# A change to a kernel

A Trainium2 kernel in raw Bass. Each change is traced through the code before it is run; then its result is given, and at the end why.

## The inputs

From the reference program:

~~~python
kernel_name = 'mk_conv_seq_d4_conv_nchw512_r2_53d69e'
~~~

The reference program's inputs, by name, type and shape:

~~~text
x: float32 [8, 256, 32, 32]
L0_conv_concepts: float32 [128, 32]
L0_conv_w_theta: float32 [32, 256]
L0_conv_w_phi: float32 [32, 256]
L0_conv_w_g: float32 [32, 256]
L0_conv_w_o: float32 [256, 32]
L0_conv_gamma_sa: float32 []
L0_conv_gamma_moca: float32 []
L1_conv_conv_w: float32 [10, 256]
L1_conv_conv_b: float32 [10]
L1_conv_lin1_w: float32 [40, 10]
L1_conv_lin2_w: float32 [10, 40]
L1_conv_gamma: float32 [1]
L2_conv_gn_scale: float32 [256]
L2_conv_gn_bias: float32 [256]
L2_conv_w_qkv: float32 [768, 256]
L2_conv_b_qkv: float32 [768]
L2_conv_w_proj: float32 [256, 256]
L2_conv_b_proj: float32 [256]
L3_conv_norm_w: float32 [256]
L3_conv_norm_b: float32 [256]
L3_conv_qkv_w: float32 [768, 256]
L3_conv_qkv_b: float32 [768]
L3_conv_proj_w: float32 [256, 256]
L3_conv_proj_b: float32 [256]
~~~

## The kernel

This version passes the check below. Parts that the changes do not touch are left out, as marked.

~~~python
from contextlib import ExitStack
import concourse.bass as bass
from concourse import mybir
B, C, N, P = 8, 256, 1024, 128
CT = C // P
HALF = 512
MT = N // P
D = 32
H = P // D
K = 10
STEPS = 2 * MT
EXPS = H * STEPS
SLOTS = 7
TILES_HALF = MT // 2
# ... lines 15 to 24 left out
P_COLS = CT * C
W3_COLS = CT * 3 * C
PAIRS = 8
TOK = 8
QUARTER = N // 4
UNITS = 8
POOL_HEADS = 7
FRONT_UNITS = ((0,), (1,), (2,), (3,), (4,), (5, 6), (7,), ())
class Tally:
    def __init__(self):
        self.k = 0
    def add(self, n=1):
        self.k += n
        return self.k
    def now(self):
        return self.k
class Ring:
    def __init__(self):
        self.free, self.step = list(range(SLOTS)), []
    def place(self):
        if self.step:
            return self.step.pop(0)
        self.free.append(self.free.pop(0))
        return self.free[-1]
    def skip(self, n):
        for _ in range(n):
# ... lines 51 to 58 stand in the diff
            if not self.free:
                self.free.append(held.pop(0))
            self.step.append(self.free.pop(0))
            return self.step[-1]
        for _ in range(H):
            held.append(take())
        for job in jobs:
            for n in range(places(job, single)):
                slot = take()
                held.insert(2 * n + 1 if job[0] == "max" else len(held), slot)
        self.free += held
def places(job, single):
    if job[0] == "v":
        return 2 if single else 1
    return {"max": 2, "late": 2, "stats": 0, "negate": 0, "apply": 0, "reread": 0, "concepts": 4, "softmax": 0, "turn": 4,
            "classes": 2, "norms": 2, "pool": 0, "regate": 0, "write": 4}.get(job[0], 1)
def wait(eng, sem, value):
    if value > 0:
        eng.wait_ge(sem, value)
QK_ORDER = ((1, 0), (0, 0), (1, 1), (0, 1))
def maxima(half):
    return [("max", half, n) for n in range(4 * TILES_HALF)]
# ... lines 81 to 83 left out
    for half in range(2):
# ... lines 85 to 119 left out
ENTRY = ([(1, ("apply",))] + list(zip((2, 3, 5, 7, 8, 10, 11, 12), (("front", _n) for _n in range(UNITS))))
         + [(MT + 1, ("stats", 0, 2)), (MT + 3, ("stats", 1, 2)), (MT + 5, ("gn", 0, 2)), (MT + 7, ("gn", 1, 2))])
def after_jobs():
    jobs = window_jobs(nxt=False, side=[(3, ("spread", -1))] + list(zip(AFTER_AT, AFTER)))
# ... lines 124 to 137 left out
def program(nc, x, w_l0, w_o, w_o_t, concepts, concepts_t, gammas, conv_w, conv_wt, conv_b, lin1_t, lin2_t,
# ... lines 139 to 144 left out
    with ctx:
        def sb(name, shape, dt=f32):
            return ctx.enter_context(nc.sbuf_tensor(name, shape, dt))
        def sem(name):
            return ctx.enter_context(nc.semaphore(name))
# ... lines 150 to 179 left out
        WP_ALL = WREG2[:, 0:P_COLS + CT]
        WP = WP_ALL[:, 0:P_COLS].rearrange("p (t c) -> p t c", t=CT)
        BP = WP_ALL[:, P_COLS:P_COLS + CT]
# ... lines 183 to 193 left out
        def exps(s, pair):
            return PR[:, (2 * s + pair) % 8, :]
# ... lines 196 to 226 left out
        WO = sb("WO", [P, H, C])
# ... lines 228 to 269 left out
        RING_SUM, RING_LAST = 6, 5
        FRONT = RB[:, 0, :]
        CP = [SUM[:, C * n:C * n + C].rearrange("p (r j g) -> p r j g", r=PAIRS, j=4) for n in range(2)]
# ... lines 273 to 277 left out
        SC = [WO[:, n, :].rearrange("p (r j g) -> p r j g", r=PAIRS, j=4) for n in range(2)]
# ... lines 279 to 287 left out
        ring_free = sem("ring_free")
# ... lines 289 to 296 left out
        half_kept = sem("half_kept")
# ... lines 298 to 305 left out
        x_out = sem("x_out")
        xin_in = sem("xin_in")
        xres_in = sem("xres_in")
        wqk_in = sem("wqk_in")
        wv_in = sem("wv_in")
        wp_in = sem("wp_in")
        gn_ready = sem("gn_ready")
        var_ready = sem("var_ready")
        pool_gn = sem("pool_gn")
        xn_ready = sem("xn_ready")
        y_ready = sem("y_ready")
        y_out = sem("y_out")
        w3_in = sem("w3_in")
        masks_in = sem("masks_in")
        masked = sem("masked")
        consts3 = sem("consts3")
        qk_full3 = sem("qk_full3")
        qk_kept3 = sem("qk_kept3")
        v_full3 = sem("v_full3")
        v_kept3 = sem("v_kept3")
        s_full3 = sem("s_full3")
        s_used3 = sem("s_used3")
# ... lines 328 to 334 stand in the diff
        o_ready3 = sem("o_ready3")
        tr_done3 = sem("tr_done3")
        ot_done3 = sem("ot_done3")
        block = ctx.enter_context(nc.Block())
        def iteration(i, window):
            u = 2 * i + 2
            last = isinstance(i, int) and i == B - 1
            first = isinstance(i, int) and i == 0
            window(u, 0, window_jobs(post=not first, gn=True, ahead=int(first), trail=not first), i)
            window(u + 1, 1, window_jobs(nxt=not last, ahead=0 if last else 2, side=ENTRY if last else ()), i)
        TILES = MT * B
        P_DMAS = PAIRS
        def tokens(n):
            i = n % MT
            first = QUARTER * (i % 4) + P * (i // 4)
            return slice(first, first + P)
        def super_tile(ap, st):
            return ap.rearrange("p (j u) -> p j u", u=QUARTER)[:, :, P * st:P * st + P]
        def xn3(b):
            return X[:, 0] if b % 2 else XN
        def quarters(ap):
            return ap.rearrange("p (j u) -> p j u", u=P)
        @block.sync
        def _(sp):
# ... lines 359 to 398 left out
                else:
                    wait(sp, y_ready, i)
                    load(out_d[i - 1], XRES, y_out)
                wait(sp, y_out, 16 * i)
                load(XRES, out_d[i], xres_in)
            for i in range(B):
                sp_iteration(i)
            def load_xres(b):
                for t in range(CT):
                    load(XRES3[b % 2][t], out_d[b, :, t], xres_in)
            def next_xin(b):
                if b == 1:
                    sp.wait_ge(xn_ready, CT * (B + 1))
                else:
                    sp.wait_ge(v_full3, MT * (b - 1))
                load(xn3(b), out_d[b], xin_in)
            def share(b, st):
                S = 2 * b + st
                sp.wait_ge(p_ready3, S + 1)
                if b > 0:
                    sp.wait_ge(pv_pool3, MT * (b - 1) + 4 * st + 4)
# ... lines 420 to 426 stand in the diff
                    load(out_d[b, :, t], XRES3[b % 2][t], y_out)
            next_xin(1)
            for b in range(B):
# ... lines 430 to 439 stand in the diff
                if b < B - 2:
                    next_xin(b + 2)
                share(b, 0)
                if b > 1:
                    sp.wait_ge(y_out, 16 * (B + CT * (b - 1)))
                    load_xres(b)
                share(b, 1)
                if b > 0:
                    store(b - 1)
            store(B - 1)
            sp.wait_ge(y_out, 16 * (B + CT * B))
        @block.tensor
        def _(pe):
            ring = Ring()
            drained, exped, kept = Tally(), Tally(), Tally()
            held, flipped, kept_qk = {}, {}, {}
            pe_need = Tally()
            mm = nc.tensor.matmul
            def fill(reader, tally, back):
                slot = ring.place()
                if slot in held:
                    wait(pe, *held[slot])
                held[slot] = (reader, tally.now() - back)
                return RING[slot]
            def fill_until(reader, value):
                slot = ring.place()
                if slot in held:
                    wait(pe, *held[slot])
                held[slot] = (reader, value)
                return RING[slot]
            def bank():
                drained.add()
                return fill(ring_free, drained, 0)
            def all_read():
                wait(pe, ring_free, drained.now())
# ... lines 475 to 482 left out
            def qk_l0(g, which, half):
                placed_l0(g, which, half)
                kept_qk[g, which, half] = drained.now()
# ... lines 486 to 492 left out
            def max_scores(u, par, half, n):
                keys, t, pair = n // (2 * TILES_HALF), n // 2 % TILES_HALF, n % 2
                if n % (2 * TILES_HALF) == 0:
                    wait(pe, ring_free, max(kept_qk[u, 0, half], kept_qk[u, 1, keys]))
                first = HALF * half + P * t
                for h in (2 * pair, 2 * pair + 1):
# ... lines 499 to 501 left out
            def flip(u, half):
# ... lines 503 to 506 left out
                flipped[half] = drained.now()
            def scores(u, par, s):
                half, mt = s // MT, s % MT
                if mt == 0:
                    wait(pe, ring_free, max(kept_qk[u, 0, half], kept_qk[u, 1, 0], kept_qk[u, 1, 1]))
# ... lines 512 to 527 left out
                if mt == 0:
                    wait(pe, ring_free, flipped[half])
# ... lines 530 to 533 left out
            def values(u, par, s):
                half, mt = s // MT, s % MT
                if mt == 0:
                    wait(pe, half_kept, 2 * (2 * u + half) - 1)
# ... lines 538 to 545 left out
            def sums(n):
                kept.add(2)
                dst = fill(half_kept, kept, 0)
# ... lines 549 to 567 left out
            def qk_product(u, which, half, batch, unit):
# ... lines 569 to 576 left out
                kept_qk[u, which, half] = drained.now()
            def group_sums(k, batch):
                dst = bank()
                wait(pe, gn_ready, 2 * batch + k + 1)
                mm(dst[:, 0:CT], GROUP, MV[:, :, 0] if k == 0 else S2[:, :],
                   start=True, stop=True).then_inc(ring_full, 1)
            def output_product(o, half, batch):
                dst = bank()
                if o == 0:
                    pe.wait_ge(wp_in, 16)
                    wait(pe, norm_done, 2 * (2 * batch + 4) - 1 + half)
                for t in range(CT):
                    last = mm(dst, WP[:, t, P * o:P * o + P], OH[t][half],
                              start=(t == 0), stop=(t == CT - 1))
                last.then_inc(ring_full, 1)
# ... lines 592 to 594 left out
            def front_qk(b, unit):
                which, pair = unit // 4, unit % 4
# ... lines 597 to 606 left out
                for h in (2 * pair, 2 * pair + 1):
# ... lines 608 to 618 left out
            def first_values(n):
                dst = (AV[:, :], FRONT)[n % 2]
                if n == 0:
                    pe.wait_ge(consts3, 1)
                    pe.wait_ge(half_kept, 2 * (2 * (2 * B + 2)) - 1)
# ... lines 624 to 631 left out
            def window(u, par, jobs, i):
                for s in range(STEPS):
                    ring.begin(jobs[s], i is None)
# ... lines 635 to 637 left out
                    for job in jobs[s][:len(jobs[s]) - len(behind)] + [("values",)] + behind:
# ... lines 639 to 665 left out
                        elif job[0] == "gn":
                            group_sums(job[1], i + job[2])
                        elif job[0] == "post":
                            output_product(*job[1:], i - 1)
# ... lines 670 to 758 left out
            def prepare(jobs):
                for job in jobs:
                    if job[0] == "gn":
                        group_sums(job[1], 0)
# ... lines 763 to 784 left out
            ring.reset()
# ... lines 786 to 795 left out
            ring.reset()
            for i in range(B):
                iteration(i, window)
            def scores3(b, st):
                pe.wait_ge(qk_kept3, 2 * UNITS * (b + 1))
                wait(pe, s_used3, 2 * b + st)
                for j in range(4):
                    mm(S4[:, j, :], MA[:, :], MB[:, :], start=True, stop=False, skip_group_check=True)
                for g in range(2 * PAIRS):
                    cg, pair = g % 2, g // 2
                    for j in range(4):
                        first = P * st + 2 * TOK * pair + TOK * cg
                        row = slice(D * j, D * j + D)
                        last = mm(S4[64 * cg:64 * cg + 64, j, 64 * pair:64 * pair + 64],
                                  QD[b % 2][row, first:first + TOK, :].rearrange("p t h -> p (t h)"),
                                  KD[b % 2][row, :, first:first + TOK],
                                  start=False, stop=True, skip_group_check=True)
                last.then_inc(s_full3, 1)
            def transpose3(n):
                pe.wait_ge(o_ready3, n + 1)
                wait(pe, ot_done3, n)
                pe.wait_ge(v_kept3, min(TILES, n + MT + 5))
                for t in range(CT):
                    last = nc.tensor.transpose(AV[:, P * t:P * t + P],
                                               O3[n % 2][:, P * t:P * t + P], IDENT)
                last.then_inc(tr_done3, 1)
            def project3(b, st, o):
                pe.wait_ge(ot_done3, MT * b + 4 * st + 4)
                dst = bank()
                for t in range(CT):
                    last = mm(quarters(dst), WP3[:, t, P * o:P * o + P], super_tile(OT[:, t, :], st),
                              start=(t == 0), stop=(t == CT - 1))
                last.then_inc(ring_full, 1)
            for reader, value in held.values():
                wait(pe, reader, value)
# ... lines 831 to 840 stand in the diff
                    if b < B - 1:
                        for unit in FRONT_UNITS[k]:
# ... lines 843 to 862 stand in the diff
        def _(act):
            cs = Tally()
            ring = Ring()
            def keep_values(u, par, half):
                wait(act, av_done, STEPS * u + MT * (half + 1))
                wait(act, norm_done, 2 * u + half)
                nc.scalar.activation(OH[par][half], AV[:, :], ACT.Copy).then_inc(half_kept, 1)
            def keep_sums(n):
                wait(act, half_done, n + 1)
                wait(act, norm_done, n)
                nc.scalar.activation(RC[:, :], RING[ring.place()], ACT.Copy).then_inc(half_kept, 1)
                wait(act, half_kept, 2 * n + 2)
                act.dma_start(R16[:, :],
                              RC[0:P:D, :].rearrange("h (p c) -> h p c", p=D)).then_inc(sums_in, 16)
            def return_inverse(n):
                wait(act, inverted, n + 1)
                act.dma_start(RC[0:P:D, :].rearrange("h (p c) -> h p c", p=D),
                              R16[:, :]).then_inc(inverse_in, 16)
            def apply3(batch):
                wait(act, pool_gn, 4 * (batch + 1))
                src = XIN if batch == B else xn3(batch - B)
                for t in range(CT):
                    nc.scalar.activation(xn3(batch - B)[:, t], src[:, t], ACT.Identity, bias=GB[:, t:t + 1],
                                         scale=GA[:, t:t + 1]).then_inc(xn_ready, 1)
            def keep_qk(b, unit, bank):
                which, pair = unit // 4, unit % 4
                act.wait_ge(qk_full3, UNITS * b + unit + 1)
                for h in (2 * pair, 2 * pair + 1):
# ... lines 891 to 905 left out
            def window(u, par, jobs, i):
                early = par == 1 and i is None
                for s in range(STEPS):
                    ring.begin(jobs[s], i is None)
# ... lines 910 to 913 left out
                    for h in range(H):
                        pair, one = h // 2, h % 2
                        wait(act, st_full, EXPS * u + H * s + h + 1)
                        if one == 0:
                            prior = s - 4
                            wait(act, av_done, STEPS * u + prior + 1)
                            if prior % MT in POOL_TILES:
                                wait(act, pool_used, 2 * POOL_SUMS * (2 * u + prior // MT)
                                     + 2 * max(POOL_TILES.index(prior % MT) - 1, 0) + pair + 1)
                            else:
                                wait(act, half_done, 2 * u + prior // MT + 1)
                        nc.scalar.activation(exps(s, pair)[:, HALF * one:HALF * one + HALF],
                                             RING[ring.place()], ACT.Exp,
                                             scale=1.0 if i is None else float(D) ** -0.5
                                             ).then_inc(exp_done, 1)
                    for job in jobs[s]:
                        if job[0] == "sums":
                            keep_sums(2 * u - 1 + s // MT)
                        elif job[0] == "front":
                            keep_qk(0, job[1], RING[ring.place()])
                        elif job[0] == "apply":
                            apply3(B)
                        else:
                            ring.skip(places(job, i is None))
# ... lines 938 to 947 left out
                    nc.scalar.activation(E[g], E[g], ACT.Exp).then_inc(act_done, 1)
                elif stage[0] == "norms":
                    act.wait_ge(cs_ready, cs.add())
                    nc.scalar.activation(NRM[g], NRM[g], ACT.Sqrt).then_inc(act_done, 1)
                elif stage[0] == "gates":
                    act.wait_ge(cs_ready, cs.add())
                    nc.scalar.activation(ZE[:, :], ZE[:, :], ACT.Sigmoid).then_inc(act_done, 1)
            act.wait_ge(cs_ready, cs.add())
            nc.scalar.activation(RWS[:, :], RW[:, :], ACT.Sqrt).then_inc(act_done, 1)
            window(0, 0, window_jobs(trail=False, single=True), None)
            window(1, 1, after_jobs(), None)
            keep_values(1, 1, 1)
            keep_sums(3)
            return_inverse(3)
            for stage in AFTER:
                after(1, stage)
            ring.reset()
            for i in range(B):
                iteration(i, window)
            def exp3(b, st):
                act.wait_ge(s_ready3, 2 * b + st + 1)
# ... lines 969 to 975 stand in the diff
                act.wait_ge(tr_done3, n + 1)
                nc.scalar.activation(OT[:, :, tokens(n)],
                                     AV[:, 0:C].rearrange("p (t q) -> p t q", t=CT),
                                     ACT.Copy).then_inc(ot_done3, 1)
            ring.only(RING_LAST)
            keep_values(2 * B + 1, 1, 1)
            keep_first(0, AV[:, :])
# ... lines 983 to 997 stand in the diff
                    if b < B - 1:
                        for unit in FRONT_UNITS[k]:
                            keep_qk(b + 1, unit, FRONT)
                    if 0 <= n < TILES:
# ... lines 1002 to 1007 stand in the diff
        def _(pool):
            gn = Tally()
            def norm_factors(batch, scale, bias):
                wait(pool, var_ready, batch + 1)
                def link(ins):
                    ins.then_inc(pool_gn, 1)
                    wait(pool, pool_gn, gn.add())
                link(nc.gpsimd.tensor_tensor(RSTD[:, :], VE[:, :], MHALF[:, :], ALU.pow))
                link(nc.gpsimd.tensor_tensor(GA[:, :], RSTD[:, :], scale, ALU.mult))
                link(nc.gpsimd.tensor_tensor(GT[:, :], MG[:, :], GA[:, :], ALU.mult))
                link(nc.gpsimd.tensor_tensor(GB[:, :], bias, GT[:, :], ALU.subtract))
            def norm_apply(batch):
                pool.wait_ge(wqk_in, 16)
                norm_factors(batch, GNS, GNB)
                for t in range(CT):
                    nc.gpsimd.tensor_scalar(XN[:, t], XIN[:, t], GA[:, t:t + 1], GB[:, t:t + 1],
                                            ALU.mult, ALU.add).then_inc(xn_ready, 1)
            def window(u, par, jobs, i):
                for s in range(STEPS):
                    half, mt = s // MT, s % MT
                    if mt in POOL_TILES[1:]:
                        rank = POOL_TILES.index(mt)
                        for pair in range(2):
                            wait(pool, exp_done, EXPS * u + H * s + 2 * pair + 2)
                            if rank == 1:
                                wait(pool, half_done, 2 * u + half)
                                so_far = exps(s - 1, pair)
                            else:
                                wait(pool, pool_used, 2 * POOL_SUMS * (2 * u + half) + 2 * (rank - 2)
                                           + pair + 1)
                                so_far = ACC[:, pair, :]
                            nc.gpsimd.tensor_tensor(ACC[:, pair, :], so_far, exps(s, pair),
                                                    ALU.add).then_inc(pool_used, 1)
                    if jobs and ("gn", 1, 1) in jobs[s]:
                        if i < B - 1:
                            norm_apply(i + 1)
                        else:
                            pool.wait_ge(w3_in, 16 * 2)
                            norm_factors(B, GNS3, GNB3)
            nc.gpsimd.memset(MHALF[:, :], -0.5)
            window(0, 0, None, None)
            window(1, 1, None, None)
            norm_apply(0)
            for i in range(B):
                iteration(i, window)
# ... lines 1053 to 1059 stand in the diff
                grid = [P, POOL_HEADS, D, NHEAD]
                nc.gpsimd.tensor_tensor(
                    PV[n % 2].rearrange("p (h d g) -> p h d g", h=NHEAD, d=D)[:, heads],
                    PTK[:, st, heads, j, :].unsqueeze(2).broadcast_to(grid),
                    VC[b % 2][i].rearrange("p (g d) -> p d g", d=D).unsqueeze(1).broadcast_to(grid),
                    ALU.mult).then_inc(pv_pool3, 1)
            norm_factors(B + 1, GNS3, GNB3)
            pool.wait_ge(av_done, STEPS * (2 * B + 2))
            for b in range(B + 1):
                for k in range(MT):
                    n = MT * b + k - 3
                    if b < B - 2 and k == (6 if b else 7):
                        norm_factors(B + b + 2, GNS3, GNB3)
                    if 0 <= n < TILES:
                        products(n)
        @block.vector
        def _(dve):
            ring = Ring()
            drained = Tally()
            steps = Tally()
            acts = Tally()
            def link(ins):
                ins.then_inc(dve_step, 1)
                dve.wait_ge(dve_step, steps.add())
            def bank():
                wait(dve, ring_full, drained.add())
                return RING[ring.place()]
            def own():
                dve.wait_ge(ring_free, drained.now())
            def split_qk(bias, which, half, par):
# ... lines 1090 to 1092 left out
                nc.vector.scalar_tensor_tensor(out=LO[par][:, which, cols], in0=src, scalar=bias,
                                               in1=HI[par][:, which, cols].bitcast(f32), op0=ALU.add,
                                               op1=ALU.subtract).then_inc(ring_free, 1)
            def keep_v(u, par, part, bias):
                src, n = bank(), 4
                wait(dve, av_done, STEPS * (u - 1))
                nc.vector.tensor_tensor(VT[par][:, n * part:n * part + n, :],
                                        src[:, 0:P * n].rearrange("p (m c) -> p m c", c=P),
                                        bias.unsqueeze(1).broadcast_to([P, n, P]),
                                        ALU.add).then_inc(ring_free, 1)
                own()
                dve.sem_inc(v_ready, 1)
            def keep_v_l0(u, part):
                nc.vector.tensor_copy(ENC[:, :], bank()).then_inc(ring_free, 1)
                keep_v(u, u, part, ZB[:, :])
            def row_max(half, n):
                keys, t, pair = n // (2 * TILES_HALF), n // 2 % TILES_HALF, n % 2
                for h in (2 * pair, 2 * pair + 1):
                    nc.vector.tensor_reduce(out=MX[:, h, t, keys:keys + 1], in_=bank(), op=ALU.max,
                                            axis=AX.X).then_inc(ring_free, 1)
# ... lines 1113 to 1116 left out
            def flip(half):
                src = bank()
                grid = [P, TILES_HALF, P]
                nc.vector.tensor_tensor(NMR[:, half, :].rearrange("p (t q) -> p t q", q=P),
                                        src[:, 0:P].unsqueeze(1).broadcast_to(grid),
                                        PICK.unsqueeze(2).broadcast_to(grid), ALU.mult).then_inc(ring_free, 1)
            def invert(n):
                wait(dve, half_kept, 2 * (n + 1))
                wait(dve, sums_in, 16 * (n + 1))
                nc.vector.reciprocal(R16[:, :], R16[:, :]).then_inc(inverted, 1)
            def normalise(par, half):
                nc.vector.tensor_tensor(OH[par][half], OH[par][half], bank(), ALU.mult).then_inc(ring_free, 1)
# ... lines 1129 to 1142 left out
            def group_stats(k, batch):
                src = bank()
                if k == 0:
                    mean, dev, square = src[:, 0:CT], src[:, CT:2 * CT], src[:, 2 * CT:3 * CT]
                    nc.vector.tensor_copy(MG[:, :], mean)
                    nc.vector.tensor_tensor(DEV[:, :], mean, MV[:, :, 0], ALU.subtract)
                    link(nc.vector.tensor_tensor(dev, mean, MV[:, :, 0], ALU.subtract))
                    link(nc.vector.tensor_tensor(square, dev, DEV[:, :], ALU.mult))
                    nc.vector.tensor_tensor(S2[:, :], square, MV[:, :, 1], ALU.add).then_inc(ring_free, 1)
                    own()
                    dve.sem_inc(gn_ready, 1)
                else:
                    nc.vector.tensor_scalar(VE[:, :], src[:, 0:CT], EPS, None, ALU.add).then_inc(ring_free, 1)
                    own()
                    dve.sem_inc(var_ready, 1)
            def residual(o, half, batch, bias):
                src = bank()
                cols = slice(HALF * half, HALF * half + HALF)
                if o == 0 and half == 0:
                    wait(dve, xres_in, 16 * (batch + 1))
                nc.vector.scalar_tensor_tensor(out=XRES[:, o, cols], in0=src, scalar=bias[:, o:o + 1],
                                               in1=XRES[:, o, cols], op0=ALU.add,
                                               op1=ALU.add).then_inc(ring_free, 1)
                if o == CT - 1 and half == 1:
                    own()
                    dve.sem_inc(y_ready, 1)
            def window(u, par, jobs, i):
                early = par == 1 and i is None
                for s in range(STEPS):
                    ring.begin(jobs[s], i is None)
                    ring.skip(H)
                    for job in jobs[s]:
                        if job[0] == "spread":
                            normalise(1 - par if job[1] else par, 1 if job[1] else 0)
                        elif job[0] in ("sums", "front", "apply"):
                            ring.skip(places(job, False))
# ... lines 1179 to 1193 left out
                        elif job[0] == "gn":
                            group_stats(job[1], i + job[2])
                        elif job[0] == "post":
                            residual(*job[1:], i - 1, BP)
                        else:
                            after(0, job)
                    if s == (2 if early else INVERT_AT) and ("sums",) in jobs[SUM_AT]:
                        invert(2 * u - 1)
                    if s == MT + INVERT_AT:
                        invert(2 * u)
# ... lines 1204 to 1206 left out
            def after(g, stage):
# ... lines 1208 to 1218 left out
                elif what == "encode":
                    nc.vector.tensor_copy(ENC[:, :], bank()).then_inc(ring_free, 1)
                elif what == "concepts":
                    for n in range(4):
                        src = bank().rearrange("p (j q) -> p j q", q=P)
                        link(nc.vector.tensor_reduce(out=CM4[:, n, :], in_=src, op=ALU.max, axis=AX.X))
                        nc.vector.tensor_tensor(E[g][:, H * n:H * n + H, :], src,
                                                CM4[:, n, :].unsqueeze(2).broadcast_to([P, H, P]),
                                                ALU.subtract).then_inc(ring_free, 1)
# ... lines 1228 to 1236 left out
                elif what == "turn":
                    for n in range(4):
                        nc.vector.tensor_copy(PT[g][:, :, P * n:P * n + P],
                                              bank().rearrange("p (j q) -> p j q", q=P)).then_inc(ring_free, 1)
                elif what == "mix":
                    nc.vector.tensor_scalar(LATC[g][:, HALF * half:HALF * half + HALF], bank(), GAM[:, 1:2], None,
                                            ALU.mult).then_inc(ring_free, 1)
                elif what == "classes":
                    for part in range(2):
# ... lines 1246 to 1248 left out
                        nc.vector.scalar_tensor_tensor(out=SQ[g][:, cols], in0=src, scalar=CB[:, :],
                                                       in1=OM[g][:, cols], op0=ALU.add,
                                                       op1=ALU.mult).then_inc(ring_free, 1)
                    own()
                    dve.sem_inc(pe_ready, 1)
                elif what == "norms":
                    for part in range(2):
                        nc.vector.tensor_copy(NRM[g][:, HALF * part:HALF * part + HALF],
                                              bank()).then_inc(ring_free, 1)
# ... lines 1258 to 1267 left out
                elif what == "hidden":
                    nc.vector.tensor_scalar(HID[:, :], bank()[0:4 * K, 0:H], 0.0, None,
                                            ALU.max).then_inc(ring_free, 1)
                elif what == "gates":
                    nc.vector.tensor_copy(ZE[:, :], bank()[:, 0:1]).then_inc(ring_free, 1)
# ... lines 1273 to 1279 left out
                elif what == "write":
                    t, part = stage[1] // 2, stage[1] % 2
                    for j in range(H):
                        xs = X[:, H * g + j, t, HALF * part:HALF * part + HALF]
                        nc.vector.tensor_tensor(xs, bank(), xs, ALU.add).then_inc(ring_free, 1)
# ... lines 1285 to 1287 left out
            def keep_weights():
                src = bank()
                nc.vector.tensor_scalar(GG[:, 0, :], src[:, 0:D], GAM[:, 0:1], None, ALU.mult)
                nc.vector.tensor_copy(GG[:, 1, :], src[:, D:2 * D]).then_inc(ring_free, 1)
            def prepare(jobs):
                for job in jobs:
                    if job[0] == "stats":
                        statistics(0)
                    elif job[0] == "gn":
                        group_stats(job[1], 0)
# ... lines 1298 to 1347 left out
            ring.reset()
            window(0, 0, window_jobs(trail=False, single=True), None)
            window(1, 1, after_jobs(), None)
            ring.skip(1)
            for stage in WRITES[:-1]:
                after(0, stage)
            invert(3)
# ... lines 1355 to 1360 left out
            ring.reset()
# ... lines 1362 to 1374 left out
                    nc.vector.memset(LB[TWO, 0:P].bitcast(f32), 1.0)
                    link(nc.vector.tensor_copy(LB[TWO, P:P + C], B3))
                    link(nc.vector.scalar_tensor_tensor(out=B3N, in0=LB[TWO, P:P + C].bitcast(f32),
                                                        scalar=IDENT[TWO, 3 * D + 1:3 * D + 2],
                                                        in1=B3N, op0=ALU.mult, op1=ALU.add))
                    link(nc.vector.tensor_scalar(LB[TWO, P:P + C], B3N, -1.0, None, ALU.mult))
                    dve.sem_inc(consts3, 1)
            def step(ins):
                ins.then_inc(dve_step, 1)
                return steps.add()
            def centre(b, st):
                S, rows = 2 * b + st, CP[st].rearrange("p r j g -> p (r j) g")
                dve.wait_ge(s_full3, S + 1)
                scored = nc.vector.tensor_reduce(
                    out=CP[st].rearrange("p r j g -> p j r g"),
                    in_=S4[:, :, :].rearrange("p j (r g t) -> p j r g t", r=PAIRS, g=NHEAD),
                    op=ALU.max, axis=AX.X)
                scored.then_inc(s_used3, 1)
                dve.wait_ge(s_used3, S + 1)
                link(nc.vector.tensor_reduce(out=M3[:, :], in_=rows, op=ALU.max, axis=AX.X))
                nc.vector.tensor_tensor(rows, rows, M3[:, :].unsqueeze(2).broadcast_to([P, 4 * PAIRS, NHEAD]),
                                        ALU.subtract).then_inc(s_ready3, 1)
# ... lines 1397 to 1403 stand in the diff
                                        R3[:, 1, :].unsqueeze(2).broadcast_to([P, 4 * PAIRS, NHEAD]),
                                        ALU.mult).then_inc(p_ready3, 1)
            def products(n):
                b, i = n // MT, n % MT
                st, j = i // 4, i % 4
                dve.wait_ge(p_kept3, 2 * b + st + 1)
                dve.wait_ge(v_kept3, n + 1)
                wait(dve, o_ready3, n - 1)
                heads = slice(POOL_HEADS, NHEAD)
                grid = [P, NHEAD - POOL_HEADS, D, NHEAD]
                nc.vector.tensor_tensor(
                    PV[n % 2].rearrange("p (h d g) -> p h d g", h=NHEAD, d=D)[:, heads],
                    CPV[st][:, :, j, :].unsqueeze(2).broadcast_to(grid),
                    VC[b % 2][i].rearrange("p (g d) -> p d g", d=D).unsqueeze(1).broadcast_to(grid),
                    ALU.mult).then_inc(pv_dve3, 1)
            def outputs(n):
                dve.wait_ge(pv_dve3, n + 1)
                dve.wait_ge(pv_pool3, n + 1)
                wait(dve, tr_done3, n - 1)
                nc.vector.tensor_reduce(out=O3[n % 2], in_=PV[n % 2].rearrange("p (c g) -> p c g", g=NHEAD),
                                        op=ALU.add, axis=AX.X).then_inc(o_ready3, 1)
            def residual3(b, st, o):
                src = bank()
                if st == 0 and o == 0:
                    dve.wait_ge(xres_in, 16 * (B + CT * max(b + 1, 2)))
                cols = super_tile(XRES3[b % 2][o], st)
                nc.vector.scalar_tensor_tensor(out=cols, in0=quarters(src), scalar=BP3[:, o:o + 1], in1=cols,
                                               op0=ALU.add, op1=ALU.add).then_inc(ring_free, 1)
                if st == 1 and o == CT - 1:
                    own()
                    dve.sem_inc(y_ready, 1)
# ... lines 1435 to 1441 stand in the diff
                for k in range(MT):
# ... lines 1443 to 1467 stand in the diff
    from concourse.bass_utils import run_bass_kernel_spmd
    a = {k: np.asarray(v) for k, v in inputs.items()}
    def column(v):
        return v.reshape(CT, P).T
    def rows(w):
        return w.T.reshape(CT, P, C).transpose(1, 0, 2)
    def heads(v):
        return np.tile(v.reshape(NHEAD, D).T, (4, 1))
    def packs(wq, wk, wv, wp, bq, bk, bv, bp, scale, bias):
        qk = np.stack([rows(wq).reshape(P, CT, 2, P), rows(wk).reshape(P, CT, 2, P)], axis=3)
        bqk = np.stack([column(bq), column(bk)], axis=2)
        return (np.concatenate([qk.reshape(P, -1), bqk.reshape(P, -1), column(scale), column(bias)], axis=1),
                np.concatenate([rows(wv).reshape(P, -1), np.broadcast_to(bv[None], (P, C))], axis=1),
                np.concatenate([rows(wp).reshape(P, -1), column(bp)], axis=1))
    w2 = a["L2_conv_w_qkv"].reshape(C // D, 3, D, C)
    b2 = a["L2_conv_b_qkv"].reshape(C // D, 3, D)
    p2 = packs(*(w2[:, n].reshape(C, C) for n in range(3)), a["L2_conv_w_proj"],
               *(b2[:, n].reshape(C) for n in range(3)), a["L2_conv_b_proj"],
               a["L2_conv_gn_scale"], a["L2_conv_gn_bias"])
    eye = np.eye(P)
    block = np.kron(np.eye(H), np.ones((D, D)))
# ... lines 1489 to 1529 left out
~~~

## The check

Each version is built for the chip and then run in the instruction-level simulator with its race detector on. The run must end, and the outputs must be finite and agree with the reference within bounds. A version can fail by a data race, a semaphore race, a deadlock, NaN or inf, wrong values, a read of memory that it has not written, or a refusal by the build. The simulator fills memory that was never written with NaN and refuses most reads of bytes that still belong to an earlier tile.

## Change 1, to the kernel above

~~~diff
--- before.py
+++ after.py
@@ -51,8 +51,8 @@
             self.place()
     def reset(self):
         self.free = list(range(SLOTS))
-    def only(self, slot):
-        self.free = [slot]
+    def only(self, *slots):
+        self.free = list(slots)
     def begin(self, jobs, single):
         held = []
         def take():
@@ -328,7 +328,7 @@
         s_ready3 = sem("s_ready3")
         e_done3 = sem("e_done3")
         p_ready3 = sem("p_ready3")
-        p_in3 = sem("p_in3")
+        p_in3 = [sem(f"p_in3{n}") for n in range(2)]
         pv_pool3 = sem("pv_pool3")
         pv_dve3 = sem("pv_dve3")
         p_kept3 = sem("p_kept3")
@@ -420,7 +420,7 @@
                     sp.wait_ge(p_kept3, 2 * (b - 1) + st + 1)
                 for pair in range(PAIRS):
                     load(PTK[2 * TOK * pair:2 * TOK * pair + 2 * TOK, st].rearrange("t h j g -> t (h j g)"),
-                         SC[st][:, pair].rearrange("p j g -> p (j g)"), p_in3)
+                         SC[st][:, pair].rearrange("p j g -> p (j g)"), p_in3[st])
             def store(b):
                 sp.wait_ge(y_ready, B + b + 1)
                 for t in range(CT):
@@ -430,10 +430,10 @@
                 if b == 0:
                     share(0, 0)
                     next_xin(2)
+                    share(0, 1)
                     sp.wait_ge(y_ready, B)
                     load_xres(1)
                     load(out_d[B - 1], XRES, y_out)
-                    share(0, 1)
                     sp.wait_ge(y_out, 16 * B)
                     load_xres(0)
                     continue
@@ -831,10 +831,12 @@
             pe.wait_ge(masked, 1)
             scores3(0, 0)
             for n in range(MT // 2):
+                if n == 3:
+                    scores3(0, 1)
                 first_values(n)
             ring.only(RING_LAST)
             sums(2 * (2 * B + 1) + 1)
-            pe.wait_ge(half_kept, 2 * (2 * (2 * B + 2)))
+            posted = 0
             for b in range(B + 1):
                 for k in range(MT):
                     n = MT * b + k - 5
@@ -843,20 +845,25 @@
                             front_qk(b + 1, unit)
                     if b == 0 and k == 2:
                         spread(2 * (2 * B + 1) + 1)
-                    if b == 0 and k == 4:
-                        for half in range(2):
-                            for o in range(CT):
-                                output_product(o, half, B - 1)
                     if 0 <= n < TILES:
                         transpose3(n)
                     if b > 0 and k in (1, 2, 5, 6):
                         project3(b - 1, k // 4, 0 if k in (1, 5) else 1)
-                    if b < B - 2 and k in ((3, 4) if b else (5, 6)):
-                        group_sums(k - (3 if b else 5), B + b + 2)
-                    if b < B and k == 3:
+                    if b < B - 2 and k in ((3, 4) if b else (4, 5)):
+                        group_sums(k - (3 if b else 4), B + b + 2)
+                    if b == 0 and k == 4:
+                        ring.only(0, 1, 2, 3)
+                        wait(pe, s_used3, 2)
+                        for half in range(2):
+                            for o in range(CT):
+                                output_product(o, half, B - 1)
+                        posted = drained.now()
+                        ring.only(RING_LAST)
+                    if 0 < b < B and k == 3:
                         scores3(b, 1)
                     if b < B - 1:
                         if k == 7:
+                            wait(pe, ring_free, posted)
                             scores3(b + 1, 0)
                         front_v(b + 1, k)
         @block.scalar
@@ -969,7 +976,7 @@
                 nc.scalar.activation(CP[st], CP[st], ACT.Exp,
                                      scale=float(D) ** -0.5).then_inc(e_done3, 1)
             def keep_p(b, st):
-                act.wait_ge(p_in3, 16 * P_DMAS * (2 * b + st + 1))
+                act.wait_ge(p_in3[st], 16 * P_DMAS * (b + 1))
                 wait(act, pv_dve3, MT * b + 4 * st)
                 nc.scalar.activation(CPV[st], PTK[:, st, POOL_HEADS:NHEAD], ACT.Copy).then_inc(p_kept3, 1)
             def keep_o(n):
@@ -983,15 +990,16 @@
             exp3(0, 0)
             keep_first(1, FRONT)
             keep_first(2, AV[:, :])
+            apply3(B + 1)
             keep_first(3, FRONT)
+            exp3(0, 1)
             keep_sums(2 * (2 * B + 1) + 1)
-            apply3(B + 1)
-            return_inverse(2 * (2 * B + 1) + 1)
+            act.wait_ge(p_ready3, 2)
             keep_p(0, 0)
             for b in range(B + 1):
                 for k in range(MT):
                     n = MT * b + k - 5
-                    if b < B and k in (1, 5) and (b, k) != (0, 1):
+                    if 0 < b < B and k in (1, 5):
                         exp3(b, k // 4)
                     if b < B and k in (3, 7) and (b, k) != (0, 3):
                         keep_p(b, k // 4)
@@ -1002,6 +1010,8 @@
                         keep_o(n)
                     if b < B - 1:
                         keep_v(b + 1, k)
+                    if b == 0 and k == 0:
+                        return_inverse(2 * (2 * B + 1) + 1)
                     if b < B - 2 and k == (6 if b else 7):
                         apply3(B + b + 2)
         @block.gpsimd
@@ -1053,7 +1063,7 @@
             def products(n):
                 b, i = n // MT, n % MT
                 st, j = i // 4, i % 4
-                pool.wait_ge(p_in3, 16 * P_DMAS * (2 * b + st + 1))
+                pool.wait_ge(p_in3[st], 16 * P_DMAS * (b + 1))
                 pool.wait_ge(v_kept3, n + 1)
                 wait(pool, o_ready3, n - 1)
                 heads = slice(0, POOL_HEADS)
@@ -1397,7 +1407,7 @@
             def weigh(b, st):
                 S, rows = 2 * b + st, CP[st].rearrange("p r j g -> p (r j) g")
                 dve.wait_ge(e_done3, S + 1)
-                wait(dve, p_in3, 16 * P_DMAS * (S - 1))
+                wait(dve, p_in3[st], 16 * P_DMAS * b)
                 link(nc.vector.tensor_reduce(out=R3[:, 0, :], in_=rows, op=ALU.add, axis=AX.X))
                 link(nc.vector.reciprocal(R3[:, 1, :], R3[:, 0, :]))
                 nc.vector.tensor_tensor(SC[st].rearrange("p r j g -> p (r j) g"), rows,
@@ -1435,7 +1445,8 @@
             ring.only(RING_LAST)
             centre(0, 0)
             weigh(0, 0)
-            invert(2 * (2 * B + 1) + 1)
+            centre(0, 1)
+            weigh(0, 1)
             dve.wait_ge(av_done, STEPS * (2 * B + 2))
             dve.wait_ge(pool_used, 2 * POOL_SUMS * 2 * (2 * B + 2))
             for b in range(B + 1):
@@ -1443,25 +1454,31 @@
                     n = MT * b + k - 4
                     if b > 0 and k in (2, 3, 6, 7):
                         residual3(b - 1, k // 4, 0 if k in (2, 6) else 1)
-                    if b == 0 and k in (4, 5):
-                        for o in range(CT):
-                            residual(o, k - 4, B - 1, BP)
                     if 0 < b < B - 2 and k in (4, 5):
                         group_stats(k - 4, B + b + 2)
-                    if b < B and k in (1, 5) and (b, k) != (0, 1):
+                    if 0 < b < B and k in (1, 5):
                         weigh(b, k // 4)
                     if 0 <= n < TILES:
                         outputs(n)
                     if 0 <= n + 1 < TILES:
                         products(n + 1)
-                    if b < B and k in (0, 4) and (b, k) != (0, 0):
+                    if 0 < b < B and k in (0, 4):
                         centre(b, k // 4)
                     if b < B - 2 and k == (2 if b else 4):
                         statistics(B + b + 2)
                     if b == 0 and k == 3:
+                        invert(2 * (2 * B + 1) + 1)
+                    if b == 0 and k == 4:
                         normalise(1, 1)
+                    if b == 0 and k == 5:
+                        group_stats(0, B + 2)
+                        ring.only(0, 1, 2, 3)
                     if b == 0 and k in (5, 6):
-                        group_stats(k - 5, B + 2)
+                        for o in range(CT):
+                            residual(o, k - 5, B - 1, BP)
+                    if b == 0 and k == 6:
+                        ring.only(RING_LAST)
+                        group_stats(1, B + 2)
 def kernel(**inputs):
     import numpy as np
     import concourse.bacc as bacc
~~~

### Trace

1. Hunks in order.
 - `Ring.only` takes several slots.
 - `p_in3` becomes two semaphores, used by `share`, `keep_p`, the pool `products` and `weigh`.
 - SP: `share(0, 1)` moves ahead of the `y_ready` wait.
 - PE: `scores3(0, 1)` moves before `first_values(3)`. The final `half_kept` wait goes. Output products move to slots 0 to 3 after `group_sums(0)`. A `posted` wait guards `scores3(b + 1, 0)`.
 - ACT: `apply3(B+1)` moves before `keep_first(3, FRONT)`, `exp3(0, 1)` before `keep_sums`, `return_inverse` to the end of k=0, and a `p_ready3` wait is added.
 - DVE: `centre`/`weigh(0, 1)` move into the prelude, `invert` to k=3, `normalise` to k=4, and the residuals to k=5,6.

2. Does any use of `p_in3` remain unindexed? The printed uses are `p_in3[st]` in all four places. `share` adds 8 × 16 = 128 per (b, st), so `16 * P_DMAS * (b + 1)` is 128 for b=0, 256 for b=1, 1024 for b=7. `weigh(b, st)` waits `16 * P_DMAS * b`, so the earlier share of that `SC[st]` has landed. With `share(0, 1)` early, two shares can be in flight; the Trainium skill's DMA page warns that two DMAs in flight on one semaphore can satisfy a wait early. The split answers that. The next share of one st waits for `pv_pool3` and `p_kept3`, so the old waits precede it.

3. Does the prelude deadlock? PE: `scores3(0,0)`, `first_values(0..2)`, then `scores3(0,1)` waits `s_used3` 1, from DVE `centre(0,0)`. DVE `weigh(0,0)` waits `e_done3` 1, from ACT `exp3(0,0)`, early in ACT's queue. `centre(0,1)` waits `s_full3` 2. ACT does `keep_first(1)`, `keep_first(2)`, `apply3(B+1)`. The last waits `pool_gn` 4(B+2), from `norm_factors(B + 1)`, whose `var_ready` comes from ENTRY's `("gn", 1, 2)` in the last window. Then `keep_first(3)` and `exp3(0,1)` follow. `weigh(0,1)` gives `p_ready3` 2. SP's `share(0,0)`, `next_xin(2)` (`v_full3` 8) and `share(0,1)` need nothing later. No cycle.

4. Does the loop deadlock at b=0? ACT stops at the end of k=0 in `return_inverse` until DVE's k=3 `invert`. DVE before that runs `products(0)`, needing `p_kept3` 1 (ACT prelude) and `v_kept3` 1. `invert` needs `half_kept` 2(4B+4) = 72 and `sums_in`, both from the prelude's `keep_sums`. PE's k=2 `spread` then gets its inverse, and DVE k=4 `normalise` reads the result. PE k=4 `group_sums(0)` waits `gn_ready` for B+2, from DVE's k=4 `statistics`, placed before `normalise`. `output_product` half 1 waits `norm_done` 4B+4 = 36, given by that normalise. The chain closes.

5. Later in b=0: DVE k=6 `outputs(2)` waits `tr_done3` 1. PE k=5 runs `transpose3(0)` before `group_sums(1)`. It needs `v_kept3` 13, from ACT k=4 after PE's k=4 `front_v`, which follows the products. The four products need only S4 to be free. No cycle here either.

6. Do PE and DVE rings agree? PE places spread in 5, `group_sums(0)` in 5, products in 0,1,2,3 (half-major), `group_sums(1)` in 5. DVE: normalise 5; at k=5 `group_stats(0)` 5, then `only(0, 1, 2, 3)` and residuals in 0,1; at k=6 residuals in 2,3, then `only(RING_LAST)` and `group_stats(1)` in 5. Same order and slots; each bank call drains once.

7. Can products overwrite scores, or scores overwrite products? `wait(pe, s_used3, 2)` says both centres have read S4. `wait(pe, ring_free, posted)` holds `scores3(1,0)` until all residuals have read. Whether slots 0 to 3 are exactly S4 lies in left-out lines, but the two waits are those such an alias needs. Earlier occupants were awaited by the `held.values()` loop.

8. What did the removed `half_kept` wait protect? Slot 5 remains guarded: `sums` records `held[5] = (half_kept, ...)`, and spread's fill waits on it. It also implied that ACT had passed `keep_first(3, FRONT)`. At k=0 PE runs `front_qk(1, 0)`, whose result `keep_qk(b + 1, unit, FRONT)` reads from FRONT. Could it overwrite `first_values(3)` before ACT reads it? A batch-1 `xn_ready` wait alone no longer helps, since `apply3(B + 1)` now precedes `keep_first(3)`. A `qk_kept3` wait would not cover it; a `v_kept3` wait would. The waits of `front_qk` are left out. This stays open as a possible race.

9. AV: `keep_first(2, AV)` precedes `apply3(B+1)` in ACT's queue, and `keep_v` follows in order. The AV waits of `front_v` are left out too, though an `xn_ready` wait would cover this bank.

10. Early writes: `weigh(0,1)` writes `SC[1]`, a slice of `WO`, and `centre(0,1)` writes `CP[1]`, a slice of `SUM`, beside the halves already written here. The remaining readers of `SUM`, and what shares bytes with `PTK` and `CPV`, are left out. ACT's added `p_ready3` wait 2 holds `keep_p(0,0)` until `weigh(0,1)` completes.

11. `M3` and `R3` reuse: `weigh(0,0)` starts after `e_done3` 1, hence after `centre(0,0)` completed. `weigh(0,1)` starts after `e_done3` 2, which follows `centre(0,1)`, later than `weigh(0,0)` on DVE. Linked reads have their waits.

12. `residual` now follows `outputs(0)` and `outputs(1)`. `outputs` writes `O3`; the residual reads banks and XRES. `xres_in` 16B was already loaded, and `y_ready` B still follows the last residual through `own()`. SP's `load_xres(1)` still waits on it. Operands are unchanged in kind, so engine legality is unaffected.

13. Weighing: counts, slots and cross-engine waits close on the printed lines, and the new aliases carry their own waits. The riskiest access is `front_qk(1, 0)` into FRONT after the `half_kept` removal, a possible race whose guard is not printed; no printed line closes it. The riskiest printed new access, products into slots 0 to 3, is closed by `wait(pe, s_used3, 2)` and `wait(pe, ring_free, posted)`. The forecast is a pass, with a race on FRONT as the main alternative.

Verdict before the run: it passes the check (chance of passing: 60 in 100).

### Result

The version passed the check. It also gave the right result on a Trainium2 chip.

## Why change 1 passed

A near version failed with a semaphore race:

~~~text
SemaphoreRace: SP (I-167) increments semaphore 152:p_in3 from 128 to 144 and is not ordered after Pool (I-20876)'s wait for it >= 128, which can be met by SP (I-156) (incremented it to 16), SP (I-157) (incremented it to 32), SP (I-158) (incremented it to 48), SP (I-159) (incremented it to 64), SP (I-160) (incremented it to 80), SP (I-161) (incremented it to 96), SP (I-162) (incremented it to 112), SP (I-163) (incremented it to 128) and also by SP (I-157) (incremented it to 32), SP (I-158) (incremented it to 48), SP (I-159) (incremented it to 64), SP (I-160) (incremented it to 80), SP (I-161) (incremented it to 96), SP (I-162) (incremented it to 112), SP (I-163) (incremented it to 128) and th [cut]
~~~

From that version to this one (the hunks that bear on the fault; 3 others are left out):

~~~diff
--- before.py
+++ after.py
@@ -329,5 +329,5 @@
         e_done3 = sem("e_done3")
         p_ready3 = sem("p_ready3")
-        p_in3 = sem("p_in3")
+        p_in3 = [sem(f"p_in3{n}") for n in range(2)]
         pv_pool3 = sem("pv_pool3")
         pv_dve3 = sem("pv_dve3")
@@ -421,5 +421,5 @@
                 for pair in range(PAIRS):
                     load(PTK[2 * TOK * pair:2 * TOK * pair + 2 * TOK, st].rearrange("t h j g -> t (h j g)"),
-                         SC[st][:, pair].rearrange("p j g -> p (j g)"), p_in3)
+                         SC[st][:, pair].rearrange("p j g -> p (j g)"), p_in3[st])
             def store(b):
                 sp.wait_ge(y_ready, B + b + 1)
@@ -977,5 +977,5 @@
                                      scale=float(D) ** -0.5).then_inc(e_done3, 1)
             def keep_p(b, st):
-                act.wait_ge(p_in3, 16 * P_DMAS * (2 * b + st + 1))
+                act.wait_ge(p_in3[st], 16 * P_DMAS * (b + 1))
                 wait(act, pv_dve3, MT * b + 4 * st)
                 nc.scalar.activation(CPV[st], PTK[:, st, POOL_HEADS:NHEAD], ACT.Copy).then_inc(p_kept3, 1)
@@ -1062,5 +1064,5 @@
                 b, i = n // MT, n % MT
                 st, j = i // 4, i % 4
-                pool.wait_ge(p_in3, 16 * P_DMAS * (2 * b + st + 1))
+                pool.wait_ge(p_in3[st], 16 * P_DMAS * (b + 1))
                 pool.wait_ge(v_kept3, n + 1)
                 wait(pool, o_ready3, n - 1)
@@ -1406,5 +1408,5 @@
                 S, rows = 2 * b + st, CP[st].rearrange("p r j g -> p (r j) g")
                 dve.wait_ge(e_done3, S + 1)
-                wait(dve, p_in3, 16 * P_DMAS * (S - 1))
+                wait(dve, p_in3[st], 16 * P_DMAS * b)
                 link(nc.vector.tensor_reduce(out=R3[:, 0, :], in_=rows, op=ALU.add, axis=AX.X))
                 link(nc.vector.reciprocal(R3[:, 1, :], R3[:, 0, :]))
~~~

The easiest break is moving `share(0, 1)` ahead of the `y_ready` wait. At b=0, `share` waits only for `p_ready3`; its `pv_pool3` and `p_kept3` waits stand under `if b > 0`. Both first shares, 8 × 16 = 128 each, can then be in flight together.

In the near version both added to one `p_in3`. The message reports SP I-167 raising it from 128 to 144, not ordered after Pool I-20876's wait for 128. I-156 to I-163 are likely `share(0, 0)`, I-167 likely the first load of `share(0, 1)`, and the wait likely that of Pool's `products(0)`. The rule behind the message: an increment that a wait did not count must be ordered after that wait or after the increments that the wait counted. The Trainium skill's DMA page gives the physical reason: a later DMA's early increments can fill the count before the earlier data has landed.

Here `p_in3[st]` gives each half its own count. The waits of `keep_p` and Pool's `products` become `16 * P_DMAS * (b + 1)`, and that of `weigh` becomes `16 * P_DMAS * b`. The next increment of one count is `share(b + 1, st)`. It follows `pv_pool3` and `p_kept3`, so Pool's and ACT's old waits are past, and `p_ready3`, so `weigh` is past its own.

In the starting kernel, the `y_ready` wait before `share(0, 1)` likely gave that order, through the residuals behind `outputs(0)` on DVE.

The trace in hindsight. Step 2 decided it: it saw two shares in flight, cited the early-increment hazard and closed it by the split and the next share's waits.

Step 5, "The four products need only S4 to be free", is false: `output_product` also waits for `wp_in` 16 and for `norm_done` up to 36, the latter counted in step 4.

Steps 8 and 9 rested on unprinted waits in `front_qk` and `front_v`. The pass shows that the checker found no race on FRONT or AV, but not which line orders them. Step 4's "given by that normalise" and step 3's `v_full3` claim also rest on left-out lines. Step 13 ranked FRONT as the main risk, while the near failure was on `p_in3`.

To carry over. When a DMA group is moved earlier so that two groups can be in flight on one semaphore, check whether the later group's increments can meet the earlier group's wait. If the semaphore is split, recount every wait and find what holds back the next increment of each.
